# A change to a kernel

A Trainium2 kernel in raw Bass. Each change is traced through the code before it is run; then its result is given, and at the end why.

## The inputs

From the reference program:

~~~python
kernel_name = 'mk_gnn_ffn_d1_gnn_r32_c3d6ba'
~~~

The reference program's inputs, by name, type and shape:

~~~text
x: float32 [3125, 256]
src: int32 [53125]
dst: int32 [53125]
edge_attr_64: float32 [53125, 64]
node_vec1: float32 [3125, 1]
L0_gnn_W_self: float32 [256, 256]
L0_gnn_W_func: float32 [256, 256]
L0_gnn_W_att: float32 [1, 576]
L0_ffn_router_w: float32 [8, 256]
L0_ffn_w1: float32 [8, 682, 256]
L0_ffn_w2: float32 [8, 256, 682]
L0_ffn_w3: float32 [8, 682, 256]
~~~

## The kernel

This version passes the check below. Parts that the changes do not touch are left out, as marked.

~~~python
# ... lines 1 to 4 stand in the diff
P = 128
N, C, EDGES, EF = 3125, 256, 53125, 64
E, H = 8, 682
TILES = -(-N // P)
NP = TILES * P
G = 512
KG = G // P
LOADS = 8
GROUPS = -(-EDGES // (LOADS * G)) * LOADS
# ... lines 14 to 16 left out
AHEAD = 12
BATCH = 4
BC = BATCH * KG
WIN = 40
PAIR = 2 * G
SETTLED = 12
BY_ACT = 2
BEHIND = SETTLED // BATCH + 2
# ... lines 25 to 37 left out
KC = C // P
# ... lines 39 to 50 left out
SLOTS = (2 * N + E * (P - 1)) // P
DUMP = NP
OUT_ROWS = NP + P
NODE_RING = AHEAD // BATCH
SUM_LAG = 4
# ... lines 56 to 66 stand in the diff
HALF_CELLS = CELLS // 2
HALF_ID = 1600
LATE = max(H + 2 * HPAD + 2 * C + C, KC * NP)
EPS = 1e-5
MASKED = -1e30
# ... lines 72 to 74 left out
assert SLOTS % RING == 0 and GROUPS % 2 == 0 and SETTLED % BATCH == 0
def build(nc, x, src, src_batch, dst, dst_by_edge, dst_ends, mark_rows, wt, w_func, w_func_t, w_self_t, att_nodes, att_edge,
# ... lines 77 to 82 left out
    with ExitStack() as ctx:
# ... lines 84 to 96 left out
        before = sb("before", [P, P])
        ones = sb("ones", [P, 2 * P])
        zero_rows = sb("zero_rows", [P, C])
        wself_sb = sb("wself_sb", [P, KC, C])
        router_sb = sb("router_sb", [P, KC, E])
# ... lines 102 to 114 left out
        logits = sb("logits", [P, TILES * E])
# ... lines 116 to 124 left out
        rt = sb("rt", [P, 4 * RB * E + 4 * RB * E + 5 * RB + (RB + 1) * E + 12 * RB + TILES + 2 * E + 6 * E + 2
# ... lines 126 to 145 left out
        src_here, o = carve(ef, o, [AHEAD // BATCH, BC], i32)
# ... lines 147 to 150 left out
        back_sb, o = carve(ef, o, [2 * BC])
        seg_max, o = carve(ef, o, [BC])
        below, o = carve(ef, o, [BC])
# ... lines 154 to 186 left out
        st6, o = carve(ef, AHEAD * KG * ZR, [NODE_RING, 6])
        mv2, o = carve(ef, o, [NODE_RING, 2])
        norm2, o = carve(ef, o, [NODE_RING, 3])
        x_in, o = carve(ef, o, [NODE_RING, C])
        hn_in, o = carve(ef, o, [NODE_RING, C])
        x_hn, o = carve(ef, o, [NODE_RING, C])
        idle, o = carve(ef, o, [NODE_RING, C])
        x2, o = carve(ef, o, [NODE_RING, C])
        hn, o = carve(ef, o, [NODE_RING, C])
        hnT_in, o = carve(ef, o, [NODE_RING, C])
        share, o = carve(ef, o, [C])
        aggT, o = carve(ef, o, [C])
        hn2T, o = carve(ef, o, [C])
# ... lines 200 to 228 left out
        shift_l, o = carve(rt, 0, [RB * E])
        ex, o = carve(rt, o, [RB * E])
        rest, o = carve(rt, o, [RB * E])
        both, o = carve(rt, o, [RB * E])
        tops, o = carve(rt, o, [2, RB * E])
        cand, o = carve(rt, o, [2 * RB * E])
        per_tile, o = carve(rt, o, [5, RB])
        prefix, o = carve(rt, o, [(RB + 1) * E])
# ... lines 237 to 244 left out
        cell_base, o = carve(rt, o, [E])
# ... lines 246 to 273 left out
        count_i, o = carve(acc, o, [E], i32)
# ... lines 275 to 290 left out
        ps = [ctx.enter_context(nc.psum_tensor(f"bank{b}", [P, 512], fp32)) for b in range(8)]
# ... lines 292 to 304 left out
        x_loaded = [sem(f"x_loaded{k}") for k in range(NODE_RING)]
# ... lines 306 to 339 left out
        or_idle = sem("or_idle")
# ... lines 341 to 347 left out
        hn2T_psum = sem("hn2T_psum")
        hn2T_ready = sem("hn2T_ready")
        logit_psum = sem("logit_psum")
        logit_ready = sem("logit_ready")
        both_stored = [sem(f"both_stored{k}") for k in range(NODE_RING)]
# ... lines 353 to 357 left out
        choice_ready = sem("choice_ready")
# ... lines 359 to 386 left out
        passed = {str(eng.engine): sem(f"passed{n}") for n, eng in enumerate((nc.vector, nc.gpsimd))}
        with ExitStack() as way:
# ... lines 389 to 402 left out
            top_ready = way_sem("top_ready")
# ... lines 404 to 437 left out
        def run(eng, total, ring, peel, stages):
            def turn(r, k):
                for lag, stage in stages:
                    q, kk = divmod(k - lag, ring)
                    t = r * ring + (k - lag)
                    if isinstance(t, int) and not 0 <= t < total:
                        continue
                    stage(t, kk, r + q)
# ... lines 446 to 455 left out
        def at_least(t, n):
            return not isinstance(t, int) or t >= n
        def held(eng):
            eng.sem_inc(passed[str(eng.engine)], 1)
        def cols(t, n, width=None):
            return bass.ds(t * n, n if width is None else width)
# ... lines 462 to 477 left out
        def split_hi(eng, e):
            for piece in range(2):
                nc.scalar.activation(split(e, 0, piece), raw(e, piece), ACT.Copy).then_inc(hi_split, 1)
        def split_lo(eng, v, e, piece):
            eng.wait_ge(hi_split, 2 * e + (1 + piece))
            if not isinstance(e, int):
# ... lines 484 to 489 left out
        def chunk_no(b, i):
            return sum(CHUNKS_OF[:b]) + i
        def chunk(b, i):
            lo, hi = ROUTES[b]
            n = hi - lo
            return [(q, lo + q % n, (chunk_no(b, i) % ROUTE_RING) * CHUNK + q % CHUNK)
                    for q in range(i * CHUNK, min((i + 1) * CHUNK, 2 * n))]
# ... lines 497 to 503 stand in the diff
            e = eng.value_load(table[0:1, bass.ds(t, 1)], min_val=0, max_val=E - 1)
            with eng.If(e > 0):
                work(e)
        def once(eng, value):
            return value if isinstance(value, int) else eng.snap(value)
# ... lines 509 to 513 left out
            with eng.Else():
                general()
        def batch(k, r):
            return r * (AHEAD // BATCH) + k // BATCH
        def pair_no(k, r):
# ... lines 519 to 526 stand in the diff
        def uses(k):
            return (TILES - k + NODE_RING - 1) // NODE_RING
        def window(eng, t):
            return eng.value_load(first_of[0:1, 0, bass.ds(t, 1)], min_val=0, max_val=NP - WIN)
        def tile_at(eng, t):
            return eng.value_load(first_of[0:1, 1, bass.ds(t, 1)], min_val=0, max_val=(TILES - 1) * ZR)
        @block.sync
        def _(sp):
# ... lines 535 to 538 left out
            for n, (t, m) in enumerate(X_LOADS):
# ... lines 540 to 542 left out
                if n == 2:
                    sp.dma_start(dst_int, dst_by_edge).then_inc(dst_in_now, 16)
                    sp.dma_start(first_of[:, :, :], dst_ends).then_inc(dst_in_now, 16)
                    sp.dma_start(first_i, dst_ends[:, 0, :].to_broadcast([P, GROUPS])).then_inc(dst_in_now, 16)
# ... lines 547 to 558 left out
            for n, (a, m) in enumerate(BLOCKS):
# ... lines 560 to 569 left out
            sp.dma_start(router_sb[:, :, :], router.rearrange("(k p) c -> p k c", p=P))\
# ... lines 571 to 583 left out
            def gates_store():
                early = ROUTES[-1][0]
                gates_out = ttab[:, C:TR].rearrange("(t p) e -> p t e", p=P)
                sp.wait_ge(gates_ready, len(ROUTES) - 1)
                sp.dma_start(gates_out[:, 0:early, :], gates[:, 0:early, :]).then_inc(gates_stored, 16)
                sp.wait_ge(gates_ready, len(ROUTES))
# ... lines 590 to 592 left out
            def node_load(j, k, r):
                if at_least(j, NODE_RING):
                    sp.wait_ge(xhn_ready, j - NODE_RING + 1)
                    sp.wait_ge(idle_ready, j - NODE_RING + 1)
                    sp.wait_ge(hs_psum, j - NODE_RING + 1)
                sp.dma_start(x_in[:, k, :], x[cols(j, P), :]).then_inc(x_loaded[k], 16)
                sp.dma_start(hn_in[:, k, :], ztab[cols(j, P), 0:C]).then_inc(x_loaded[k], 16)
                sp.dma_start(hnT_in[:, k, :].rearrange("p (c n) -> p c n", n=P), hnT[:, :, cols(j, P)]).then_inc(x_loaded[k], 16)
            def in_order():
                def src_load(t, k, r):
                    if k % BATCH:
                        return
                    if at_least(t, AHEAD):
                        for i in range(BATCH):
                            sp.wait_ge(z_gathered[k + i], 16 * KG * r)
                        src_of(k // BATCH, batch(k, r))
                    if isinstance(t, int) and t == AHEAD - BATCH:
                        later_vectors(2 * W_RING)
                    if isinstance(t, int) and t in EXPERTS_AFTER:
# ... lines 612 to 614 left out
                def vectors_later(t, k, r):
                    if isinstance(t, int) and t in VECTORS_AT:
                        vectors_load(VECTORS_AT[t])
                def marks_load(t, k, r):
                    if k % BATCH:
                        return
                    b = batch(k, r)
# ... lines 622 to 624 left out
                    for i, (of, lo) in enumerate(((0, 0), (0, 1), (1, 2), (1, 1))):
                        sp.dma_start(run_marks[slot][0:BC, i * P:(i + 1) * P],
                                     marks_tab[of, bass.ds(b * BC + lo, BC), :]).then_inc(run_marks_in[slot], 16)
                run(sp, GROUPS, AHEAD, SP_PEEL, [(0, src_load), (0, vectors_later), (0, marks_load),
                                                 (SETTLED + 13, tiled(node_load))])
# ... lines 630 to 632 left out
            def general():
                later_vectors(W_LOADS)
                sp.wait_ge(edge_score_ready, len(PARTS))
                def load(n, k, r):
# ... lines 637 to 643 left out
                    sp.dma_start(dst_in[:, k * G:(k + 1) * G], dst[bass.ds(g, 1), :].to_broadcast([P, G]))\
# ... lines 645 to 650 left out
                run(sp, TILES, NODE_RING, TILES // NODE_RING, [(0, node_load)])
# ... lines 652 to 655 left out
            sp.wait_ge(logit_ready, TILES)
            for k in range(NODE_RING):
# ... lines 658 to 662 left out
            for e in range(RAW, E):
                for piece in range(2):
                    sp.wait_ge(lo_split[piece], e + 1 - RAW)
                for n, (a, b) in enumerate(CHUNKS):
# ... lines 667 to 672 left out
        def _(pool):
# ... lines 674 to 676 left out
            nc.gpsimd.memset(before[:, :], 1.0).then_inc(blank, 1)
            nc.gpsimd.memset(ones[:, :], 1.0).then_inc(pool_consts, 1)
# ... lines 679 to 681 left out
            nc.gpsimd.affine_select(out=before[:, :], in_=before[:, :], compare_op=ALU.is_gt, fill=0.0,
# ... lines 683 to 692 left out
            def in_order():
                def gather(t, k, r):
                    pool.wait_ge(batch_src_in[k // BATCH], 16 * (r + 1))
                    if isinstance(t, int) and t == X_SLOTS:
# ... lines 697 to 708 left out
            def general():
# ... lines 710 to 720 left out
                def add_s1(n, k, r):
                    pool.wait_ge(load_gathered[k], 16 * KG * (r + 1))
                    nc.gpsimd.tensor_tensor(q[:, k * KG:(k + 1) * KG], edge_score[:, cols(group(n), KG)],
# ... lines 724 to 729 left out
            for k in range(NODE_RING):
# ... lines 731 to 752 left out
            def second_expert(t, k, r):
                if isinstance(t, int) and t == RING - 1:
# ... lines 755 to 758 left out
        def _(act):
# ... lines 760 to 763 left out
            def hnT_copy(t):
                act.wait_ge(hnT_psum, t + 1)
                nc.scalar.activation(hnT[:, :, t * P:(t + 1) * P],
                                     ps[t % 4][:, 0:C].rearrange("p (c n) -> p c n", n=P), ACT.Copy)\
                    .then_inc(hnT_ready, 1)
            def s_copy(n):
# ... lines 770 to 772 left out
                nc.scalar.activation(scal_by_tile[:, a // P:(a + m) // P, 0], two[:, 1, :], ACT.Copy).then_inc(z_ready, 1)
                nc.scalar.activation(rows[:, a // P:(a + m) // P, C], two[:, 0, :], ACT.Copy).then_inc(z_ready, 1)
            def s2_copy(n):
                a, m = BLOCKS[n]
                act.wait_ge(s2_psum, n + 1)
                nc.scalar.activation(s2_row[:, a:a + m], ps[2 + n % 2][:, 0:m], ACT.Copy).then_inc(s2_spread, 1)
# ... lines 779 to 790 left out
            def scores_copy(part):
# ... lines 792 to 795 left out
                nc.scalar.activation(score_rows[0:n, :], ps[1][0:n, 0:G], ACT.Copy).then_inc(w_copied, 1)
            scores_copy(0)
            act.wait_ge(pool_consts, 9)
            nc.scalar.activation(acc[:, :], zero_rows[:, 0:1].to_broadcast([P, (TILES + 1) * ZR]), ACT.Copy)\
                .then_inc(ones_set, 1)
            def share_of(j, k, r):
# ... lines 802 to 804 left out
                nc.scalar.activation(share, acc[:, cols(j, ZR, C)], ACT.Copy,
                                     scale=inv_den[:, cols(j, 1)]).then_inc(share_ready, 1)
            def aggT_copy(j, k, r):
# ... lines 808 to 810 left out
                nc.scalar.activation(aggT, ps[4][:, C:2 * C], ACT.Copy).then_inc(aggT_ready, 1)
            def idle_of(j, k, r):
                act.wait_ge(den_ready, j + 1)
                act.wait_ge(x_loaded[k], 48 * (r + 1))
                if at_least(j, NODE_RING):
                    act.wait_ge(x2_ready, j - NODE_RING + 1)
                nc.scalar.activation(idle[:, k, :], hn_in[:, k, :], ACT.Copy,
                                     scale=no_edge[:, cols(j, 1)]).then_inc(idle_ready, 1)
# ... lines 819 to 822 left out
            def hn_second(j, k, r):
                act.wait_ge(norm2_ready, j + 1)
                if at_least(j, NODE_RING):
                    act.wait_ge(both_stored[k], 32 * r)
                    act.wait_ge(hn2T_psum, j - NODE_RING + 1)
                nc.scalar.activation(hn[:, k, :], x2[:, k, :], ACT.Identity, bias=norm2[:, k, 2:3],
                                     scale=norm2[:, k, 1:2]).then_inc(hn2_ready, 1)
            def hn2T_copy(j, k, r):
                act.wait_ge(hn2T_psum, j + 1)
                if at_least(j, 1):
                    act.wait_ge(logit_psum, j)
                nc.scalar.activation(hn2T, ps[7][:, 0:C], ACT.Copy).then_inc(hn2T_ready, 1)
            def x2_store(j, k, r):
                act.wait_ge(x2_ready, j + 1)
                act.dma_start(out[cols(j, P), :], x2[:, k, :]).then_inc(both_stored[k], 16)
            def hn2_store(j, k, r):
                act.wait_ge(hn2_ready, j + 1)
                act.dma_start(ttab[cols(j, P), 0:C], hn[:, k, :]).then_inc(both_stored[k], 16)
            def exp_of(b):
                n = ROUTES[b][1] - ROUTES[b][0]
                act.wait_ge(shifted, b + 1)
                nc.scalar.activation(ex[:, 0:n * E], shift_l[:, 0:n * E], ACT.Exp).then_inc(exp_ready, 1)
            def keep_tokens():
                act.wait_ge(token_psum, sum(CHUNKS_OF))
                nc.scalar.activation(kept[0:HALF_CELLS, :, :], ps[1][0:HALF_CELLS, 0:2 * P].rearrange("c (h p) -> c h p", p=P),
                                     ACT.Copy).then_inc(pick_ready, 1)
            def in_order():
                def later_scores(t, k, r):
                    for part in range(1, len(PARTS)):
                        if isinstance(t, int) and t == COPY_AT[part]:
# ... lines 853 to 857 left out
                def back_copy(t, k, r):
                    if k % BATCH:
                        return
                    act.wait_ge(runs_back, batch(k, r) + 1)
                    if at_least(t, BATCH):
                        act.wait_ge(top_ready, batch(k, r))
                    nc.scalar.activation(back_sb, ps[4][:, 0:2 * BC], ACT.Copy).then_inc(back_ready, 1)
                def exps(t, k, r):
                    if k % BATCH:
                        return
                    act.wait_ge(below_ready, batch(k, r) + 1)
                    nc.scalar.activation(prob[:, k * KG:k * KG + BC], below, ACT.Exp).then_inc(prob_ready, 1)
                    act.wait_ge(prob_ready, batch(k, r) + 1)
                    nc.scalar.activation(prob_neg[:, k * KG:k * KG + BC], prob[:, k * KG:k * KG + BC], ACT.Copy,
                                         scale=-1.0).then_inc(neg_ready, 1)
                def distance(t, k, r):
                    for c in range(BY_ACT):
                        last = nc.scalar.activation(dist[:, k % 2, c * P:(c + 1) * P], iota_row[:, :], ACT.Abs,
                                                    bias=dst_at[:, cols(t * KG + c, 1)], scale=-1.0)
                    last.then_inc(dist_ready, 1)
                def spread(t, k, r):
                    act.wait_ge(neg_ready, batch(k, r) + 1)
# ... lines 880 to 887 left out
                run(act, GROUPS, AHEAD, PEEL, [(7, exps), (7, spread), (6, back_copy), (6, distance), (0, later_scores),
                                               (SETTLED + 12, tiled(aggT_copy)), (SETTLED + 10, tiled(share_of)),
                                               (SETTLED + 10, tiled(idle_of)), (SETTLED + 16, tiled(std2)),
                                               (SETTLED + 15, tiled(x2_store)), (SETTLED + 18, tiled(hn_second)),
                                               (SETTLED + 20, tiled(hn2T_copy)), (SETTLED + 19, tiled(hn2_store)),
                                               (SETTLED + 22, route)])
                exp_of(len(ROUTES) - 1)
# ... lines 895 to 898 left out
            def general():
                for part in range(1, len(PARTS)):
                    scores_copy(part)
                def q_copy(s, k, r):
# ... lines 903 to 905 left out
                    nc.scalar.activation(q_step[:, k, :], q[:, cols(s % LOADS, KG)], ACT.Copy).then_inc(q_ready, 1)
# ... lines 907 to 918 left out
                def probT_copy(s, k, r):
# ... lines 920 to 922 left out
                    nc.scalar.activation(probT[:, k % 2, :], ps[2 + k % 2][:, 0:G], ACT.Copy)\
                        .then_inc(probT_ready, 1)
                run(act, PAIRS, RING, 2, [(0, q_copy), (2, exps), (3, probT_copy)])
                run(act, TILES, NODE_RING, TILES // NODE_RING, [(0, share_of), (1, aggT_copy), (0, idle_of), (3, std2), (3, x2_store),
                                                   (4, hn_second), (4, hn2_store), (5, hn2T_copy)])
                for b in range(len(ROUTES)):
# ... lines 929 to 935 left out
            def second_hi(t, k, r):
                if isinstance(t, int) and t == 1:
                    act.wait_ge(raw_in, 2)
                    split_hi(act, 1)
            def hi_parts(t, k, r):
                if isinstance(t, int) and t < 2:
                    return
                if isinstance(t, int) and t == 2:
# ... lines 944 to 949 left out
            def xT_copy(t, k, r):
# ... lines 951 to 953 left out
                nc.scalar.activation(xT_hi[:, (k % 2) * C:(k % 2 + 1) * C], ps[4][:, 0:C], ACT.Copy)\
# ... lines 955 to 960 left out
            def hidT_copy(t, k, r):
# ... lines 962 to 964 left out
                nc.scalar.activation(hidT_hi[:, 0:4 * P], ps[6][:, 0:4 * P], ACT.Copy).then_inc(hidT_hi_ready, 1)
                nc.scalar.activation(hidT_hi[:, 4 * P:6 * P], ps[7][:, 0:2 * P], ACT.Copy).then_inc(hidT_hi_ready, 1)
# ... lines 967 to 973 left out
        def _(pe):
            mm, tr = nc.tensor.matmul, nc.tensor.transpose
            pe.wait_ge(pool_consts, 4)
            pe.wait_ge(att_in, 16 * 2)
            for m in range(KC):
                for k in range(KC):
                    last = mm(ps[7][:, 2 * m:2 * m + 2], wf_nat[:, k, m * P:(m + 1) * P], att_n[:, k, :],
                              start=(k == 0), stop=(k == KC - 1))
            last.then_inc(att_psum, 1)
            def transposed(bank, rows_ap, chunks=KC):
                for c in range(chunks):
                    last = tr(bank[:, c * P:(c + 1) * P], rows_ap[:, c * P:(c + 1) * P], ident[:, :])
                return last
# ... lines 987 to 991 left out
            def s_of(t):
# ... lines 993 to 997 left out
                for c in range(KC):
                    last = mm(ps[5 + n % 2][:, at:at + 2], hnT[:, c, t * P:(t + 1) * P], att_v[:, c, :],
# ... lines 1000 to 1010 left out
            mm(ps[7][0:1, 0:1], bad[:, 4:5], ones[:, 0:1], start=True, stop=True).then_inc(bad_psum, 1)
            def s2_block(n):
# ... lines 1013 to 1016 left out
                for i in range(m // P):
                    last = mm(ps[2 + n % 2][:, i * P:(i + 1) * P], scal_by_tile[:, a // P + i, 0:1].to_broadcast([P, P]),
# ... lines 1019 to 1024 left out
            def scores_of(n):
# ... lines 1026 to 1030 left out
                for m in range(W_GROUPS // 2):
                    g = n * W_GROUPS + 2 * m - first
                    last = mm(ps[1][0:end - first, 0:G], att_pad[:, GROUPS - 2 - g:GROUPS - 2 - g + end - first],
# ... lines 1034 to 1045 left out
            pe.wait_ge(weights_in, 16 * 3)
            def share_T(j, k, r):
                pe.wait_ge(share_ready, j + 1)
                if at_least(j, 1):
                    pe.wait_ge(aggT_ready, j)
# ... lines 1051 to 1063 stand in the diff
                for c in range(KC):
                    last = mm(ps[6][:, 0:C], aggT[:, c * P:(c + 1) * P], wfunc_sb[:, c, :],
                              start=False, stop=(c == KC - 1))
                last.then_inc(hs_psum, 1)
            def hn2_T(j, k, r):
                pe.wait_ge(hn2_ready, j + 1)
                if at_least(j, 1):
                    pe.wait_ge(logit_ready, j)
                transposed(ps[7], hn[:, k, :]).then_inc(hn2T_psum, 1)
            def logits_of(j, k, r):
                pe.wait_ge(hn2T_ready, j + 1)
                for c in range(KC):
                    last = mm(ps[7][:, C:C + E], hn2T[:, c * P:(c + 1) * P], router_sb[:, c, :],
                              start=(c == 0), stop=(c == KC - 1))
                last.then_inc(logit_psum, 1)
            def route_rest(first):
                for b in range(first, len(ROUTES)):
                    rank_of(b)
                    for i in range(CHUNKS_OF[b]):
                        tokens_of(b, i)
                slots_of()
            def rank_of(b):
# ... lines 1086 to 1097 stand in the diff
                pe.wait_ge(onehot_ready, chunk_no(b, i) + 1)
                for q, j, at in chunk(b, i):
                    last = mm(ps[1][0:HALF_CELLS, 0:2 * P], hot_cell[:, at, :], hot_row[:, at, :], start=(b == 0 and q == 0),
                              stop=(b == len(ROUTES) - 1 and q == 2 * (ROUTES[b][1] - ROUTES[b][0]) - 1))
                last.then_inc(token_psum, 1)
            def slots_of():
                pe.wait_ge(pick_ready, 2)
                for h in range(2):
                    last = mm(ps[2][:, 0:SLOTS], kept[0:HALF_CELLS, h, :], pick[0:HALF_CELLS, h, :], start=(h == 0),
                              stop=(h == 1))
                last.then_inc(token_psum, 1)
# ... lines 1109 to 1118 stand in the diff
                            scores_of(PART_LOADS[part][0] + t - PART_AT[part])
                        if isinstance(t, int) and t == COPY_AT[part] + 1:
                            scores_back(part)
                def score_rows_of(t, k, r):
                    if k % BATCH:
                        return
                    at = k * KG
                    pe.wait_ge(e_ready, t + BATCH + 1 if not isinstance(t, int) else min(t + BATCH + 1, GROUPS))
                    if at_least(t, BATCH):
                        pe.wait_ge(runs_ready, batch(k, r))
                    for i, (lo, order) in enumerate(((0, ident), (1, ident), (2, mirror), (1, mirror))):
                        last = mm(ps[0][0:BC, i * P:(i + 1) * P], e_ring[:, at + lo:at + lo + BC], order[:, :],
                                  start=True, stop=True)
                    last.then_inc(rows_psum, 1)
                def runs_T(t, k, r):
                    if k % BATCH:
                        return
                    pe.wait_ge(runs_ready, batch(k, r) + 1)
                    if at_least(t, BATCH):
                        pe.wait_ge(back_ready, batch(k, r))
                    if at_least(t, BEHIND * BATCH):
                        pe.wait_ge(aggT_ready, batch(k, r) - BEHIND + 1)
                    for i in range(2):
                        last = mm(ps[4][:, i * BC:(i + 1) * BC], run_max[0:BC, (2 * i + 1) * P:(2 * i + 2) * P],
                                  ident[0:BC, 0:BC], start=True, stop=True)
                    last.then_inc(runs_back, 1)
                def mirror_back(t, k, r):
# ... lines 1146 to 1151 stand in the diff
                    pe.wait_ge(back_ready, min(rows_back, GROUPS // BATCH) if isinstance(j, int) else rows_back)
                    share_T(j, k, r)
                def weighted(t, k, r):
                    u = pair_no(k, r)
                    pe.wait_ge(hot_prob, t + 1)
                    pe.wait_ge(hot_prob_too, t + 1)
                    if k % 2 == 0 and at_least(u, 2):
                        pe.wait_ge(sums_added, u - 1)
                        pe.wait_ge(next_added, u - 1)
                    for c in range(KG):
                        last = mm(ps[2 + k // 2 % 2][:, 0:ZR], prob_hot[:, k % 3, c * P:(c + 1) * P], zg[:, k * KG + c, :],
# ... lines 1163 to 1169 stand in the diff
            def general():
                for part in range(1, len(PARTS)):
                    for n in range(*PART_LOADS[part]):
                        scores_of(n)
                    scores_back(part)
                pe.wait_ge(edge_score_ready, len(PARTS))
                def scores(s, k, r):
# ... lines 1177 to 1179 left out
                    for c in range(KG):
                        last = mm(ps[k % 2][:, c * P:(c + 1) * P], q_step[:, k, c:c + 1].to_broadcast([P, P]),
# ... lines 1182 to 1189 left out
                def weighted(s, k, r):
# ... lines 1191 to 1195 left out
                    for c in range(KG):
                        last = mm(ps[4 + b][:, 0:ZR], probT[:, b, c * P:(c + 1) * P], zg_flat[:, bass.ds(at + c * ZR, ZR)],
# ... lines 1198 to 1200 left out
                run(pe, TILES, NODE_RING, TILES // NODE_RING, [(0, share_T), (1, node_parts), (5, hn2_T), (5, logits_of)])
# ... lines 1202 to 1211 left out
            def up(e, k, lo, n, banks):
                at = once(pe, (e % 2) * (2 * WE) + lo)
                for bank, w in zip(banks, (W1_AT, W3_AT)):
                    passes = [(x, part * WE, c) for x, part in ((xT_hi, 0), (xT_hi, 1), (xT_lo, 0))
                              for c in range(KC)]
                    for i, (x, part, c) in enumerate(passes):
                        last = mm(bank[:, 0:n], x[:, (k % 2 * KC + c) * P:(k % 2 * KC + c + 1) * P],
# ... lines 1219 to 1236 left out
            def hidden_T(t, k, r):
# ... lines 1238 to 1241 left out
                for i, (a, n) in enumerate(HC):
                    last = tr(ps[6 + i // 4][:, (i % 4) * P:(i % 4 + 1) * P], hid[:, k % 2, a:a + P], ident[:, :])
                last.then_inc(hidT_psum, 1)
            def down(t, k, r):
# ... lines 1246 to 1251 left out
                def high(i):
                    return mm(ps[5][:, 0:2 * C].rearrange("p (b c) -> p b c", c=C), hidT_hi[:, i * P:(i + 1) * P],
# ... lines 1254 to 1258 left out
                for i in range(NH - 1):
                    mm(ps[5][:, 0:C], hidT_lo[:, i * P:(i + 1) * P],
# ... lines 1261 to 1264 left out
        def _(dve):
            v = nc.vector
            count = [0]
            def link(ins):
                count[0] += 1
                ins.then_inc(chain, 1)
                dve.wait_ge(chain, count[0])
            v.memset(eps[:, :], EPS).then_inc(eps_ready, 1)
            tiles_in = {t + i: n for n, (t, m) in enumerate(X_LOADS) for i in range(m)}
# ... lines 1274 to 1308 left out
            v.tensor_tensor(dst_rel.rearrange("p (g c) -> p g c", c=KG), dst_rel.rearrange("p (g c) -> p g c", c=KG),
                            first_f.unsqueeze(2).to_broadcast([P, GROUPS, KG]), ALU.subtract)
            link(v.tensor_tensor(broken, here, far, ALU.is_equal))
            link(v.tensor_reduce(bad[:, 1:2], broken, AX.X, ALU.max))
            link(v.tensor_scalar(broken, dst_rel, float(WIN), None, ALU.is_ge))
            link(v.tensor_reduce(bad[:, 2:3], broken, AX.X, ALU.max))
            starts = first_f.rearrange("p (u two) -> p u two", two=2)
            v.tensor_tensor(order_bad[:, 0:(GROUPS - SETTLED) // BATCH],
                            first_f.rearrange("p (j b) -> p j b", b=BATCH)[:, SETTLED // BATCH:GROUPS // BATCH, 0],
                            thr[:, 0:(GROUPS - SETTLED) // BATCH], ALU.is_lt)
            v.memset(order_bad[:, (GROUPS - SETTLED) // BATCH:TILES], 0.0)
            link(v.tensor_tensor(order_bad[:, TILES:TILES + GROUPS // 2], starts[:, :, 1], starts[:, :, 0], ALU.subtract))
            link(v.tensor_scalar(order_bad[:, TILES:TILES + GROUPS // 2], order_bad[:, TILES:TILES + GROUPS // 2],
                                 float(P - WIN), None, ALU.is_gt))
# ... lines 1323 to 1329 left out
            v.tensor_scalar(valid[:, :], node_id[:, :], float(N), None, ALU.is_lt)
# ... lines 1331 to 1334 left out
            v.tensor_scalar(first_of[0:1, 1, :], first_of[0:1, 1, :], float(ZR), None, ALU.mult)
# ... lines 1336 to 1348 left out
            v.tensor_scalar(exp_neg, iota_row[:, 0:E], -float(E), None, ALU.add)
            v.tensor_scalar(prefix[:, 0:E], iota_row[:, 0:E], float(TILES), None, ALU.mult)
            v.tensor_scalar(cell_base, iota_row[:, 0:E], float(TILES * P), None, ALU.mult)
            v.scalar_tensor_tensor(token_id, node_id[:, :], float(HALF_ID), node_id[:, :], ALU.is_ge, ALU.add)
            v.tensor_scalar(no_row, valid[:, TILES - 1:TILES], -1.0, 1000.0, ALU.add, ALU.mult)
            link(v.tensor_scalar(cell_after, cell_d, -float(TILES), None, ALU.is_gt))
            v.tensor_scalar(token_id, token_id, -float(HALF_ID), None, ALU.add)
# ... lines 1356 to 1367 left out
            def den_of(j, k, r):
                den = acc[:, bass.ds(j * ZR + (C + 1), 1)]
                v.tensor_scalar(has_edge[:, cols(j, 1)], den, 0.0, None, ALU.is_gt)
                v.tensor_scalar(no_edge[:, cols(j, 1)], den, 0.0, None, ALU.is_le)
                v.tensor_scalar(den_col[:, cols(j, 1)], den, 1e-30, None, ALU.max).then_inc(den_clear, 1)
                dve.wait_ge(den_clear, j + 1)
                v.reciprocal(inv_den[:, cols(j, 1)], den_col[:, cols(j, 1)]).then_inc(den_ready, 1)
# ... lines 1375 to 1377 left out
            def where_edge(j, k, r):
                dve.wait_ge(hs_psum, j + 1)
                dve.wait_ge(idle_ready, j + 1)
                v.scalar_tensor_tensor(idle[:, k, :], ps[6][:, 0:C], has_edge[:, cols(j, 1)], idle[:, k, :],
                                       ALU.mult, ALU.add).then_inc(or_idle, 1)
            def residual(j, k, r):
                dve.wait_ge(or_idle, j + 1)
                dve.wait_ge(xhn_ready, j + 1)
                if at_least(j, NODE_RING):
                    dve.wait_ge(both_stored[k], 32 * r)
                    dve.wait_ge(hn2_ready, j - NODE_RING + 1)
# ... lines 1389 to 1399 left out
                v.reciprocal(norm2[:, k, 1:2], norm2[:, k, 0:1]).then_inc(rstd2_ready, 1)
            def neg_mean2(j, k, r):
                dve.wait_ge(rstd2_ready, j + 1)
                v.scalar_tensor_tensor(norm2[:, k, 2:3], mv2[:, k, 0:1], -1.0, norm2[:, k, 1:2], ALU.mult,
                                       ALU.mult).then_inc(norm2_ready, 1)
            def logit_copy(j, k, r):
                dve.wait_ge(logit_psum, j + 1)
                v.tensor_copy(logits[:, cols(j, E)], ps[7][:, C:C + E]).then_inc(logit_ready, 1)
            def tiles_of(b):
                lo, hi = ROUTES[b]
                n = hi - lo
                def over_e(a):
                    return a.unsqueeze(2).to_broadcast([P, n, E])
                def view(a):
                    return a[:, 0:n * E].rearrange("p (t e) -> p t e", e=E)
                lg = logits[:, lo * E:hi * E].rearrange("p (t e) -> p t e", e=E)
                return lo, hi, n, lg, over_e, view
            def largest_of(b, of, best, top):
                lo, hi, n, lg, over_e, view = tiles_of(b)
                en = exp_neg.unsqueeze(1).to_broadcast([P, n, E])
                eq, first = cand[:, 0:RB * E], per_tile[:, 4, 0:n]
# ... lines 1421 to 1424 left out
            def first_choice(b):
                lo, hi, n, lg, over_e, view = tiles_of(b)
                best = per_tile[:, 0, 0:n]
                dve.wait_ge(logit_ready, hi)
# ... lines 1429 to 1431 left out
            def second_choice(b):
                lo, hi, n, lg, over_e, view = tiles_of(b)
# ... lines 1434 to 1437 left out
                if b:
                    was = ROUTES[b - 1][1] - ROUTES[b - 1][0]
                    v.tensor_copy(prefix[:, 0:E], prefix[:, was * E:(was + 1) * E])
                chosen = v.tensor_tensor(both[:, 0:n * E], tops[:, 0, 0:n * E], tops[:, 1, 0:n * E], ALU.add)
                if hi == TILES:
                    link(chosen)
# ... lines 1444 to 1449 stand in the diff
                    if i < n - 1:
                        link(added)
                added.then_inc(choice_ready, 1)
            def gates_of(b):
                lo, hi, n, lg, over_e, view = tiles_of(b)
# ... lines 1455 to 1459 left out
                link(v.tensor_tensor(view(rest), view(shift_l), view(both), ALU.mult))
                link(v.tensor_reduce(inv, view(rest), AX.X, ALU.add))
                link(v.tensor_scalar(inv, inv, 1e-9, None, ALU.add))
                link(v.reciprocal(inv, inv))
                v.tensor_tensor(gates[:, lo:hi, :], view(rest), over_e(inv), ALU.mult).then_inc(gates_ready, 1)
            def ranks_of(b):
                lo, hi, n, lg, over_e, view = tiles_of(b)
# ... lines 1467 to 1476 stand in the diff
                v.tensor_scalar(row_i[:, 0:m], rank_i[:, 0:m], 2 * P - 1, None, ALU.bitwise_and)
                link(v.tensor_scalar(cell_i[:, 0:m], rank_i[:, 0:m], 8, None, ALU.logical_shift_right))
                v.tensor_copy(row_of[:, 0:m], row_i[:, 0:m])
                link(v.tensor_copy(cell_f[:, 0:m], cell_i[:, 0:m]))
                if hi == TILES:
                    ends = row_of[:, 0:m].rearrange("p (c t) -> p c t", c=2)[:, :, n - 1]
                    link(v.tensor_scalar(ends, ends, no_row, None, ALU.add))
            def one_hots(b, i):
                if chunk_no(b, i) >= ROUTE_RING:
                    dve.wait_ge(token_psum, chunk_no(b, i) - ROUTE_RING + 1)
                for q, j, at in chunk(b, i):
                    v.tensor_scalar(hot_row[:, at, :], iota_h, row_of[:, q:q + 1], None, ALU.is_equal)
                    last = v.tensor_scalar(hot_cell[:, at, :], iota_h[:, 0:HALF_CELLS], cell_f[:, q:q + 1], token_id[:, j:j + 1],
                                           ALU.is_equal, ALU.mult)
                last.then_inc(onehot_ready, 1)
            def route_rest(first):
# ... lines 1493 to 1498 stand in the diff
                        one_hots(b, i)
                v.tensor_scalar(dump_p, node_id[:, 0:1], float(DUMP - HALF_ID), None, ALU.add)
                link(v.tensor_scalar(tiles_i, count_i, 7, None, ALU.logical_shift_right))
                link(v.tensor_copy(e8[:, 0, :], tiles_i))
                link(v.tensor_scalar(e8[:, 0, :], e8[:, 0, :], 1.0, None, ALU.max))
                link(v.tensor_tensor_scan(e8[:, 1, :], ones[:, 0:E], e8[:, 0, :], 0.0, ALU.mult, ALU.add))
                link(v.tensor_tensor(e8[:, 2, :], e8[:, 1, :], e8[:, 0, :], ALU.subtract))
                link(v.tensor_tensor(at_cell, of_cell, e8[:, 2, :].unsqueeze(1).to_broadcast([P, 2, E]), ALU.mult))
# ... lines 1507 to 1511 left out
                dve.wait_ge(token_psum, sum(CHUNKS_OF) + 1)
                v.tensor_scalar(unused, ps[2][:, 0:SLOTS], 0.0, dump_p, ALU.is_equal, ALU.mult)
                link(v.tensor_scalar(upper, ps[2][:, 0:SLOTS], 0.0, None, ALU.is_gt))
                link(v.scalar_tensor_tensor(tok, ps[2][:, 0:SLOTS], float(HALF_ID), upper, ALU.add, ALU.subtract))
# ... lines 1516 to 1518 left out
                link(v.tensor_tensor(exp_cmp, e8[:, 2, 1:E].unsqueeze(1).to_broadcast([P, SLOTS, E - 1]),
                                     iota_row[:, 0:SLOTS].unsqueeze(2).to_broadcast([P, SLOTS, E - 1]), ALU.is_le))
# ... lines 1521 to 1524 left out
            def in_order():
                def route(t, k, r):
                    b, i = early_route(t)
                    if i == 0:
                        first_choice(b)
# ... lines 1530 to 1540 stand in the diff
                    for part in range(1, len(PARTS)):
                        if isinstance(t, int) and t == COPY_AT[part] + 3:
                            scores_kept(part)
                def runs(t, k, r):
                    if k % BATCH:
                        return
                    b = batch(k, r)
# ... lines 1548 to 1552 left out
                    v.tensor_tensor_scan(run_max[0:BC, :], run_marks[k // BATCH][0:BC, :], ps[0][0:BC, 0:G], MASKED,
                                         ALU.add, ALU.max).then_inc(runs_ready, 1)
                def plus_s1(t, k, r):
                    at_window.append(window(dve, t))
                    dve.wait_ge(z_gathered[k], 16 * KG * (r + 1))
                    v.tensor_tensor(score0[:, k % 2, :], edge_score[:, cols(t, KG)],
                                    zg[:, k * KG:(k + 1) * KG, C], ALU.add).then_inc(with_s1, 1)
                    v.tensor_tensor(hot, near, dst_rel[:, cols(t, KG)].unsqueeze(2).to_broadcast([P, KG, WIN]),
                                    ALU.is_equal).then_inc(hot_ready, 1)
                def s2_at(t, k, r):
                    dve.wait_ge(hot_ready, t + 1)
                    v.tensor_tensor(hot_s2, hot, s2_row[:, bass.ds(at_window.pop(), WIN)].unsqueeze(1)
                                    .to_broadcast([P, KG, WIN]), ALU.mult).then_inc(hot_s2_ready, 1)
# ... lines 1566 to 1584 left out
                def largest(t, k, r):
                    if k % BATCH:
                        return
                    b = batch(k, r)
                    dve.wait_ge(back_ready, b + 1)
                    dve.wait_ge(mirrored, b + 1)
                    v.tensor_tensor(seg_max, back_sb[:, 0:BC], ps[5][:, 0:BC], ALU.max).then_inc(top_ready, 1)
                def spread_rest(t, k, r):
                    dve.wait_ge(prob_ready, batch(k, r) + 1)
                    if at_least(t, 3):
                        dve.wait_ge(sums_psum, t - 2)
                    for c in range(BY_ACT, KG):
                        at = k * KG + c
                        last = v.tensor_scalar(prob_hot[:, k % 3, c * P:(c + 1) * P], iota_row[:, :],
                                               dst_at[:, cols(t * KG + c, 1)], prob[:, at:at + 1], ALU.is_equal, ALU.mult)
                    last.then_inc(hot_prob_too, 1)
                def shifted_down(t, k, r):
                    if k % BATCH:
                        return
                    dve.wait_ge(top_ready, batch(k, r) + 1)
                    v.tensor_tensor(below, e_ring[:, 1 + k * KG:1 + k * KG + BC], seg_max, ALU.subtract)\
                        .then_inc(below_ready, 1)
                def add_sums(t, k, r):
# ... lines 1608 to 1612 left out
                    if isinstance(t, int) and t == 1:
# ... lines 1614 to 1617 left out
                    for to, of, done in ((at, here_first, sums_added), (at + ZR, here_next, next_added)):
                        v.scalar_tensor_tensor(acc[:, bass.ds(to, ZR)], ps[2 + k // 2 % 2][:, 0:ZR], of[:, cols(t - 1, 1)],
                                               acc[:, bass.ds(to, ZR)], ALU.mult, ALU.add).then_inc(done, 1)
                def settled_den(j, k, r):
                    pairs = j * (BATCH // 2) + SETTLED // 2
                    if isinstance(j, int):
# ... lines 1624 to 1627 left out
                run(dve, GROUPS, AHEAD, PEEL, [(5, runs), (7, largest), (0, plus_s1), (7, shifted_down), (9, add_sums),
                                               (0, s2_at), (SETTLED + 9, tiled(settled_den)),
                                               (SETTLED + 14, tiled(where_edge)), (0, s2_sum),
                                               (SETTLED + 13, tiled(x_plus_hn)), (SETTLED + 14, tiled(residual)),
                                               (0, plus_s2), (SETTLED + 15, tiled(stats2)), (SETTLED + 17, tiled(inv_std2)),
                                               (0, leaky), (SETTLED + 15, tiled(mean_var2)),
                                               (SETTLED + 17, tiled(neg_mean2)), (SETTLED + 22, tiled(logit_copy)),
                                               (7, spread_rest), (0, later_scores), (SETTLED + 22, route)])
                v.memset(tick[:, :], 0.0).then_inc(stream_over, 1)
                route_rest(len(ROUTES) - 1)
            def general():
# ... lines 1639 to 1645 left out
                def mask_of(s, k, r):
                    dve.wait_ge(dst_here_now, s + 1)
                    v.tensor_scalar(mask[:, k % 2, :], dst_in[:, cols(s % LOADS, G)], node(s),
# ... lines 1649 to 1683 left out
                def add_sum(s, k, r):
# ... lines 1685 to 1687 left out
                    at = acc[:, cols(tile(s), ZR)]
# ... lines 1689 to 1694 left out
                run(dve, TILES, NODE_RING, TILES // NODE_RING, [(0, den_of), (0, x_plus_hn), (2, where_edge), (2, residual), (2, stats2),
# ... lines 1696 to 1699 left out
            def split_turns():
# ... lines 1701 to 1706 left out
                v.scalar_tensor_tensor(behind_f, exp_f, float(E - 1), behind_f, ALU.is_lt, ALU.mult)
# ... lines 1708 to 1820 left out
~~~

## The check

Each version is built for the chip and then run in the instruction-level simulator with its race detector on. The run must end, and the outputs must be finite and agree with the reference within bounds. A version can fail by a data race, a semaphore race, a deadlock, NaN or inf, wrong values, a read of memory that it has not written, or a refusal by the build. The simulator fills memory that was never written with NaN and refuses most reads of bytes that still belong to an earlier tile. The race detector takes semaphore waits and drains, with what follows from them, as order. Queue order serves between TensorE's matmuls and transposes, except in the row-tile case below; on another engine it does not order a compute instruction's write after an earlier compute instruction's read, whatever the distance. It also counts as data races, when nothing orders them, two engines on one PSUM bank and 32-partition quadrant, reads included; two matmuls from different row tiles of one tiling mode into one bank and quadrant; and two Pool instructions in which different Q7 cores both read or both write the same 16 partitions, the cores being counted from each operand's start partition. A wait on an engine's compute instruction covers its earlier compute instructions. Most reads of SBUF or PSUM bytes last written under another tensor's name are refused, padding included.

## Change 1, to the kernel above

~~~diff
--- before.py
+++ after.py
@@ -1,4 +1,3 @@
-import functools
 from contextlib import ExitStack
 import concourse.bass as bass
 from concourse import mybir
@@ -56,11 +55,13 @@
 SLOPE = 0.01
 QE = GROUPS * G // P
 EXPERTS_AFTER = (44,)
+LAST_AT = BATCH * (TILES - 2) + 1
 PEEL = GROUPS // AHEAD
 SP_PEEL = GROUPS // AHEAD
 ROUTES = ((0, 7), (7, 14), (14, 20), (20, TILES))
 RB = max(hi - lo for lo, hi in ROUTES)
 ROUTE_RING = 2
+RANK_AT = 2 * BC
 CHUNK = 3
 CHUNKS_OF = [-(-2 * (hi - lo) // CHUNK) for lo, hi in ROUTES]
 CELLS = E * TILES
@@ -497,7 +498,7 @@
         def early_route(t):
             for b, (lo, hi) in enumerate(ROUTES[:-1]):
                 i = t - BATCH * (hi - 1)
-                if 0 <= i < 5 + CHUNKS_OF[b]:
+                if 0 <= i < 9 + CHUNKS_OF[b]:
                     return b, i
             return None, None
         def split_named(eng, table, t, work):
@@ -519,8 +520,10 @@
             return r * (AHEAD // 2) + k // 2
         def tiled(stage):
             def at_group(t, k, r):
+                if t == LAST_AT:
+                    stage(TILES - 1, (TILES - 1) % NODE_RING, (TILES - 1) // NODE_RING)
                 j = r * NODE_RING + k // BATCH
-                if k % BATCH or (isinstance(j, int) and j >= TILES):
+                if k % BATCH or j >= TILES - 1:
                     return
                 stage(j, k // BATCH, r)
             return at_group
@@ -1051,13 +1054,10 @@
                 for c in range(KC):
                     last = tr(ps[4][:, C + c * P:C + (c + 1) * P], share[:, c * P:(c + 1) * P], ident[:, :])
                 last.then_inc(aggT_psum, 1)
-            def node_parts(j, k, r, in_stream=False):
+            def node_parts(j, k, r):
                 pe.wait_ge(x_loaded[k], 48 * (r + 1))
                 if at_least(j, 1):
                     pe.wait_ge(or_idle, j)
-                for b, (lo, hi) in enumerate(ROUTES[:-1]):
-                    if in_stream and j == hi + 2:
-                        pe.wait_ge(choice_ready, 3 * b + 3)
                 for c in range(KC):
                     mm(ps[6][:, 0:C], hnT_in[:, k, c * P:(c + 1) * P], wself_sb[:, c, :], start=(c == 0), stop=False)
                 pe.wait_ge(aggT_ready, j + 1)
@@ -1086,12 +1086,11 @@
                 lo, hi = ROUTES[b]
                 n = hi - lo
                 pe.wait_ge(choice_ready, 3 * b + 1)
-                pe.wait_ge(or_idle, min(hi + 2, TILES))
-                mm(ps[6][:, C:C + n * E], before[:, :], both[:, 0:n * E], start=True, stop=False)
+                mm(ps[5][:, RANK_AT:RANK_AT + n * E], before[:, :], both[:, 0:n * E], start=True, stop=False)
                 pe.wait_ge(choice_ready, 3 * b + 2)
-                last = mm(ps[6][:, C:C + n * E], ones[:, 0:P], prefix[:, 0:n * E], start=False, stop=True)
+                last = mm(ps[5][:, RANK_AT:RANK_AT + n * E], ones[:, 0:P], prefix[:, 0:n * E], start=False, stop=True)
                 if b == len(ROUTES) - 1:
-                    last = mm(ps[6][:, C + RB * E:C + (RB + 1) * E], ones[:, 0:P], prefix[:, n * E:(n + 1) * E],
+                    last = mm(ps[5][:, RANK_AT + RB * E:RANK_AT + (RB + 1) * E], ones[:, 0:P], prefix[:, n * E:(n + 1) * E],
                               start=True, stop=True)
                 last.then_inc(rank_psum, 1)
             def tokens_of(b, i):
@@ -1109,10 +1108,11 @@
             def in_order():
                 def route(t, k, r):
                     b, i = early_route(t)
-                    if i == 2:
+                    if i == 6:
+                        pe.wait_ge(top_ready, min(ROUTES[b][1] + 8, GROUPS // BATCH))
                         rank_of(b)
-                    elif b is not None and 5 <= i < 5 + CHUNKS_OF[b]:
-                        tokens_of(b, i - 5)
+                    elif b is not None and i >= 9:
+                        tokens_of(b, i - 9)
                 def later_scores(t, k, r):
                     for part in range(1, len(PARTS)):
                         if isinstance(t, int) and 0 <= t - PART_AT[part] < PART_LOADS[part][1] - PART_LOADS[part][0]:
@@ -1146,6 +1146,9 @@
                     if k % BATCH:
                         return
                     pe.wait_ge(back_ready, batch(k, r) + 1)
+                    for b, (lo, hi) in enumerate(ROUTES[:-1]):
+                        if batch(k, r) == hi + 8:
+                            pe.wait_ge(choice_ready, 3 * b + 3)
                     mm(ps[5][:, 0:BC], mirror[:, :], back_sb[:, BC:2 * BC], start=True, stop=True).then_inc(mirrored, 1)
                 def share_behind(j, k, r):
                     rows_back = j + BEHIND
@@ -1163,7 +1166,7 @@
                                   start=(k % 2 == 0 and c == 0), stop=(k % 2 == 1 and c == KG - 1))
                     last.then_inc(sums_psum, 1)
                 run(pe, GROUPS, AHEAD, PEEL, [(4, score_rows_of), (8, weighted), (6, mirror_back),
-                                              (SETTLED + 11, tiled(share_behind)), (SETTLED + 13, tiled(functools.partial(node_parts, in_stream=True))),
+                                              (SETTLED + 11, tiled(share_behind)), (SETTLED + 13, tiled(node_parts)),
                                               (SETTLED + 19, tiled(hn2_T)), (SETTLED + 21, tiled(logits_of)),
                                               (5, runs_T), (SETTLED + 22, route), (0, later_scores)])
                 route_rest(len(ROUTES) - 1)
@@ -1444,6 +1447,8 @@
                     chosen = v.tensor_tensor(view(both), view(both), over_e(valid[:, lo:hi]), ALU.mult)
                 chosen.then_inc(choice_ready, 1)
                 dve.wait_ge(choice_ready, 3 * b + 1)
+            def prefix_of(b):
+                n = ROUTES[b][1] - ROUTES[b][0]
                 for i in range(n):
                     added = v.tensor_tensor(prefix[:, (i + 1) * E:(i + 2) * E], prefix[:, i * E:(i + 1) * E],
                                             both[:, i * E:(i + 1) * E], ALU.add)
@@ -1467,10 +1472,10 @@
                 m = 2 * n
                 dve.wait_ge(rank_psum, b + 1)
                 if hi == TILES:
-                    link(v.scalar_tensor_tensor(count_i, ps[6][:, C + RB * E:C + (RB + 1) * E], float(P - 1), cell_base,
+                    link(v.scalar_tensor_tensor(count_i, ps[5][:, RANK_AT + RB * E:RANK_AT + (RB + 1) * E], float(P - 1), cell_base,
                                                 ALU.add, ALU.subtract))
                 v.tensor_tensor(cand[:, 0:m * E].rearrange("p (c x) -> p c x", c=2), tops[:, :, 0:n * E],
-                                ps[6][:, C:C + n * E].unsqueeze(1).to_broadcast([P, 2, n * E]), ALU.mult).then_inc(choice_ready, 1)
+                                ps[5][:, RANK_AT:RANK_AT + n * E].unsqueeze(1).to_broadcast([P, 2, n * E]), ALU.mult).then_inc(choice_ready, 1)
                 dve.wait_ge(choice_ready, 3 * b + 3)
                 link(v.tensor_reduce(rank_f[:, 0:m], cand[:, 0:m * E].rearrange("p (q e) -> p q e", e=E), AX.X, ALU.add))
                 link(v.tensor_copy(rank_i[:, 0:m], rank_f[:, 0:m]))
@@ -1493,6 +1498,7 @@
                 for b in range(first, len(ROUTES)):
                     first_choice(b)
                     second_choice(b)
+                    prefix_of(b)
                     gates_of(b)
                     ranks_of(b)
                     for i in range(CHUNKS_OF[b]):
@@ -1530,11 +1536,13 @@
                     elif i == 1:
                         second_choice(b)
                     elif i == 2:
-                        ranks_of(b)
+                        prefix_of(b)
                     elif i == 3:
                         gates_of(b)
-                    elif b is not None and i < 4 + CHUNKS_OF[b]:
-                        one_hots(b, i - 4)
+                    elif i == 7:
+                        ranks_of(b)
+                    elif b is not None and 8 <= i < 8 + CHUNKS_OF[b]:
+                        one_hots(b, i - 8)
                 near = iota_row[:, 0:WIN].unsqueeze(1).to_broadcast([P, KG, WIN])
                 at_window = []
                 def later_scores(t, k, r):
~~~

### Trace

1. The diff, hunk by hunk.
- The `functools` import goes. Its only printed use, `functools.partial(node_parts, in_stream=True)`, goes too.
- `LAST_AT = BATCH * (TILES - 2) + 1` and `RANK_AT = 2 * BC` are new.
- `early_route` now spans `9 + CHUNKS_OF[b]` turns.
- `tiled` runs tile `TILES - 1` at group `LAST_AT`, and the regular rule stops at `j >= TILES - 1`.
- `node_parts` loses its `choice_ready` wait. `rank_of` moves from `ps[6]` to `ps[5]` at column `RANK_AT` and loses its `or_idle` wait.
- PE `route` ranks at `i == 6` behind `top_ready`, and places tokens from `i >= 9`.
- `mirror_back` gains a `choice_ready` wait at batch `hi + 8`.
- DVE: `prefix_of` is split out of `second_choice`, `ranks_of` reads `ps[5]`, `route_rest` calls `prefix_of`, and `route` has new indices.

2. Constants. TILES = 25, GROUPS = 104, AHEAD = 12, BATCH = 4, BC = 16, NODE_RING = 3, SETTLED = 12, 26 batches, LAST_AT = 4*23+1 = 93, RANK_AT = 32. CHUNKS_OF = 5, 5, 4, 4. Largest rank column: 32 + 8*8 = 96, far inside the 512 fp32 of a bank. Nothing overlaps `ps[5][:, 0:BC]`, which ends at 16.

3. Does the rank matmul collide with readers of `ps[5]`? PE `route` has lag 34, so `i == 6` falls on turn 4(hi-1)+6+34 = 4hi+36. `mirror_back` has lag 6, so batch b falls on turn 4b+6. The last one before the rank is batch hi+7, at 4hi+34. Its DVE reader `largest` increments `top_ready`, and batch hi+7 brings that to hi+8. The new wait `pe.wait_ge(top_ready, min(ROUTES[b][1] + 8, GROUPS // BATCH))` asks for exactly that. For hi = 7 that is 15, and for hi = 20 it is min(28, 26) = 26. The access is ordered.

4. Does the next `mirror_back` overrun the ranks, or block for ever? Batch hi+8 is on PE turn 4hi+38 and waits for `choice_ready >= 3b+3`. DVE `ranks_of` is at i = 7, turn 4hi+37, and needs only `rank_psum` from PE turn 4hi+36. In DVE turns up to 4hi+37, `largest` of batch hi+8 has not come (it is at 4hi+39), and `add_sums` at lag 9 needs `weighted` at lag 8, an earlier PE turn. No cycle. The increment comes from the instruction that reads `ps[5]`, so the read is covered. For route 2, batch 28 does not exist; the final `rank_of(3)` instead waits for `choice_ready >= 10`, which is past the 9 of `ranks_of(2)`.

5. Counts of `choice_ready`: each route still gives one from `chosen`, one from `added`, one from `cand`, in that order on DVE. PE waits for 3b+1 and 3b+2 at turn 4hi+36, while DVE issues them at i = 1 and 2, turns 4hi+31 and 4hi+32. Tokens: DVE `one_hots(b, i-8)` at i = 8, PE `tokens_of(b, i-9)` at i = 9, so the consumer trails by one turn. Closed.

6. Now `tiled`. Formerly tile j ran at group 4j, so tiles 23 and 24 were at 92 and 96. Now tile 24 runs at 93, one turn after tile 23. At t = 93, `k % BATCH` is 9 % 4 = 1, so the regular branch returns after `stage(24, 0, 8)`. At t = 96, `j >= TILES - 1` returns. Each stage therefore runs once for tile 24. The question is whether stages of tiles 23 and 24 with different lags on one queue now interleave in a way the waits cannot meet.

7. `share_T`: lag 23, tile 23 at PE turn 115, tile 24 at 116. The latter waits for `aggT_ready >= 24`, given by ACT `aggT_copy(23)` at turn 116, which needs only PE turn 115. ACT before that runs `share_of(24)`, `idle_of(24)` at 115; the printed wait of `idle_of`, `x2_ready >= 22`, needs tile 21. The first wait lines of `share_of` are left out. `node_parts`: lag 25, turns 117 and 118; tile 24 waits for `or_idle >= 24`, from DVE `where_edge(23)` at turn 118, which needs `hs_psum >= 24` from PE turn 117. No loop on the printed waits.

8. `hn2_T` has lag SETTLED + 19 = 31 and `logits_of` lag SETTLED + 21 = 33, both on PE. Turns:
- tile 22 (group 88): `hn2_T` 119, `logits_of` 121;
- tile 23 (group 92): `hn2_T` 123, `logits_of` 125;
- tile 24 (group 93): `hn2_T` 124, `logits_of` 126.
So `hn2_T(24)` precedes `logits_of(23)` in PE's stream. `run` walks the stages turn by turn, each with `t = r * ring + (k - lag)`, which fixes this order.

9. What does `hn2_T(24)` wait for? `if at_least(j, 1): pe.wait_ge(logit_ready, j)` with j = 24 asks for `logit_ready >= 24`. The printed increment is in `logit_copy`, one a tile, after `dve.wait_ge(logit_psum, j + 1)`. The 24th is tile 23's, and it needs `logit_psum >= 24`, whose increment is the last matmul of `logits_of(23)`. That matmul stands at PE turn 125, behind the wait at turn 124.

10. Can anything get past it? Before, `hn2_T(24)` was at 96+31 = 127, after `logits_of(23)` at 125, so the spacing of four groups made the wait legal. Now the spacing is one, below the lag difference of two. The Trainium skill's page on TensorE says that only LDWEIGHTS may be pulled ahead and that matmuls keep program order, so `logits_of(23)` cannot pass a wait in PE's own stream. `logit_ready` stays at 23. DVE then stops at `logit_copy(23)`, and ACT at `hn2T_copy(24)`, since `hn2T_psum` never reaches 25.

11. Remaining places: loss of the `ps[6]` waits matches the rank leaving that bank. `general` calls `node_parts` without `in_stream`, so its signature fits. `settled_den(24)` now comes at DVE turn 114, still after the last `add_sums` at turn 112.

12. Weighing. The move to `ps[5]` is ordered by `top_ready` and `choice_ready`. The moved last tile puts `hn2_T(24)` in front of `logits_of(23)` on one in-order queue while waiting for its result. That holds on every schedule of the in-order branch, and no earlier fault was found. The forecast is a deadlock near the end of the stream.

Verdict before the run: it deadlocks (chance of passing: 4 in 100).

### Result

The version deadlocked.

~~~text
DeadlockException: Deadlock detected!
simulate(): machine quiescent with 52 timeline(s) still parked — deadlock:
  core 0 I-11073: parked on SemWait { wait: SyncWait { sync_type: semaphore, id: 172, ant_name: Some("logit_ready"), wait_mode: sem_ge_imm, wait_value: Some(24), wait_reg: None }, receive_overhead_ns: 29 }
  core 0 I-19875: parked on SemWait { wait: SyncWait { sync_type: semaphore, id: 171, ant_name: Some("logit_psum"), wait_mode: sem_ge_imm, wait_value: Some(24), wait_reg: None }, receive_overhead_ns: 7 }
[cut]
~~~

## Trying a fix

Steps 8 to 10 found this: the parked wait for `logit_ready` 24 is `hn2_T(24)`, and that for `logit_psum` 24 is `logit_copy(23)`. Lags 31 and 33, with `hn2_T` listed first, require three groups between tiles; `LAST_AT` gives one.

~~~diff
--- before.py
+++ after.py
@@ -56,5 +56,5 @@
 QE = GROUPS * G // P
 EXPERTS_AFTER = (44,)
-LAST_AT = BATCH * (TILES - 2) + 1
+LAST_AT = BATCH * (TILES - 2) + 3
 PEEL = GROUPS // AHEAD
 SP_PEEL = GROUPS // AHEAD
~~~

`LAST_AT` becomes 95, still ahead of the old 96. `logits_of(23)` stands at PE turn 125, `logit_copy(23)` at DVE turn 126 and `hn2_T(24)` at PE turn 126, so the wait can be met. Group 95 has `k` 11, so the regular branch returns, and tile 24 runs once. The other printed tile waits look back to earlier turns. The remaining risk is a race in the move to `ps[5]` that the deadlock hid, or a left-out wait; both seem small. Chance of passing: 89 in 100.

The patched version passed the check.

The run confirms that spacing three removes the deadlock; the patched version was not run on a chip. The patch cures the fault and gives up two of the three groups gained: 95 against 93, before the change 96. The forecast's "look back to earlier turns" is false: `residual` waits for `or_idle` from `where_edge`, listed before it on the same turn. Listing `logits_of` before `hn2_T` with spacing two is another, untested place to mend.

## Why change 1 failed

The deciding rule is queue order: a wait on an engine's own queue cannot be met by work that stands behind it there. It comes from the in-order PE stream, where, by the Trainium skill's TensorE page, matmuls keep program order. The four-group spacing protected these lines before: `hn2_T(24)` came at turn 127. On the in-order branch a chip would hang too, since the code's own waits form the cycle.

The trace in hindsight. The forecast was right, and by the true cause. Step 8 decided it with turn 124 for `hn2_T(24)` against 125 for `logits_of(23)`; steps 9 and 10 turned that into the waits that the message prints.

The recounts that decide steps 3, 4 and 11 hold: turns 4hi+34, 4hi+36 and 4hi+38 around the rank, and 114 against 112 for `settled_den(24)`. Step 7 says itself that the first waits of `share_of` are left out. It names one printed wait of `idle_of` as if it were the only one, though `den_ready` and `x_loaded` are printed too, and its "needs only PE turn 115" for `aggT_copy(23)` rests on left-out lines as well. The run stopped at `hn2_T(24)`, which stands behind `share_T(24)` and `node_parts(24)` on PE, so none of those waits blocked. The patched version keeps the `ps[5]` move, so its pass supports the closings of steps 3 to 5 in the checker.

To carry over. When one iteration of a software pipeline is moved closer to its predecessor, compare the new spacing with the lag difference of every two stages on one in-order queue: an earlier stage that waits, directly or through another engine, for the predecessor's later stage deadlocks once the spacing is smaller. At equal spacing, the order in the stage list decides.
